# A change to a kernel

A Trainium2 kernel in Tile. Each change is traced through the code before it is run; then its result is given, and at the end why.

## The inputs

From the reference program:

~~~python
kernel_name = 'mk_seq_preln_d1_jaxref_r4_85541d'
_drawn_inputs = setup_inputs
def setup_inputs(seed: int=0):
    np.random.seed(seed)
    _w = jnp.asarray
    def _L0_attn_setup():
        import jax, jax.numpy as jnp
        import numpy as np
        B, T, D, H = (64, 128, 256, 256)
        key = jax.random.key(seed)
        k1, k2, k3 = jax.random.split(key, 3)
        scale = 0.02
        return {'x': jax.random.normal(k1, (B, T, D), dtype=jnp.float32), 'Wi': jax.random.normal(k2, (H, D), dtype=jnp.float32) * scale, 'bi': jnp.zeros((H,), dtype=jnp.float32), 'Wh': jax.random.normal(k3, (H, H), dtype=jnp.float32) * scale, 'bh': jnp.zeros((H,), dtype=jnp.float32)}
    _L0_attn_in = _L0_attn_setup()
    def _L0_ffn_setup():
        import jax, jax.numpy as jnp
        import numpy as np
        B, T, D = (4, 512, 256)
        H, DH, E, SEL = (8, 64, 5, 2)
        def _topk_mask(logits, k):
            _, idx = jax.lax.top_k(logits, k)
            return jnp.sum(jax.nn.one_hot(idx, logits.shape[-1], dtype=logits.dtype), axis=-2)
        key = jax.random.key(seed)
        ks = jax.random.split(key, 7)
        s = 0.02
        x = jax.random.normal(ks[0], (B, T, D), dtype=jnp.float32)
        Wq = jax.random.normal(ks[1], (D, H * DH), dtype=jnp.float32) * s
        Wk = jax.random.normal(ks[2], (D, H * DH), dtype=jnp.float32) * s
        Ws = jax.random.normal(ks[3], (D, H * E), dtype=jnp.float32) * s
        Wd = jax.random.normal(ks[4], (D, H * E), dtype=jnp.float32) * s
        Wv = jax.random.normal(ks[5], (E, D, DH), dtype=jnp.float32) * s
        Wo = jax.random.normal(ks[6], (E, DH, D), dtype=jnp.float32) * s
        return {'x': x, 'Wq': Wq, 'Wk': Wk, 'Ws': Ws, 'Wd': Wd, 'Wv': Wv, 'Wo': Wo}
    _L0_ffn_in = _L0_ffn_setup()
    _d = {'L0_attn_x': _L0_attn_in['x'], 'L0_attn_Wi': _L0_attn_in['Wi'], 'L0_attn_bi': _L0_attn_in['bi'], 'L0_attn_Wh': _L0_attn_in['Wh'], 'L0_attn_bh': _L0_attn_in['bh'], 'L0_ffn_Wq': _L0_ffn_in['Wq'], 'L0_ffn_Wk': _L0_ffn_in['Wk'], 'L0_ffn_Ws': _L0_ffn_in['Ws'], 'L0_ffn_Wd': _L0_ffn_in['Wd'], 'L0_ffn_Wv': _L0_ffn_in['Wv'], 'L0_ffn_Wo': _L0_ffn_in['Wo']}
    _x0 = _d['L0_attn_x']
    _d['L0_attn_x'] = jax.random.normal(jax.random.fold_in(jax.random.key(seed), 1), (2, 2048, 256), dtype=_x0.dtype)
    del _x0
    return _d
def setup_inputs(seed=0):
    import zlib
    import numpy as np
    out = dict(_drawn_inputs(seed))
    spreads = {'L0_attn_bi': (0.0, 0.1), 'L0_attn_bh': (0.0, 0.1)}
    factors = {'L0_ffn_Wq': 8.0,
     'L0_ffn_Wk': 8.0,
     'L0_ffn_Ws': 7.448,
     'L0_ffn_Wd': 5.795,
     'L0_ffn_Wv': 2.752,
     'L0_ffn_Wo': 2.773}
    for name, (base, spread) in spreads.items():
        noise = np.random.default_rng([zlib.crc32(name.encode()), seed]).standard_normal(out[name].shape)
        drawn = base * np.exp(spread * noise) if base else spread * noise
        out[name] = jnp.asarray(drawn.astype(out[name].dtype))
    for name, factor in factors.items():
        out[name] = (out[name] * factor).astype(out[name].dtype)
    return out
~~~

## The kernel

This version passes the check below. Parts that the changes do not touch are left out, as marked.

~~~python
from contextlib import ExitStack
import concourse.bass as bass
import concourse.tile as tile
from concourse import mybir
from concourse.masks import make_identity
from concourse._compat import with_exitstack
F32 = mybir.dt.float32
I32 = mybir.dt.int32
AF = mybir.ActivationFunctionType
ALU = mybir.AluOpType
AX = mybir.AxisListType
P = 128
EPS = 1e-5
PSUM = bass.MemoryType.PSUM
# ... lines 15 to 30 left out
):
    nc = tc.nc
    B, T, D = x.shape
    E, _, DH = Wv.shape
    H = Wq.shape[1] // DH
    KC = D // P
    NCH = T // P
    NP = H // 2
    QB = 512
    NQ = T // QB
    QS = QB // P
    ED = E * DH
    HE = H * E
    SCALE = float(DH) ** -0.5
    const = ctx.enter_context(tc.tile_pool(name="const", bufs=1))
    keep = ctx.enter_context(tc.tile_pool(name="keep", bufs=1))
    rw = ctx.enter_context(ExitStack())
    rconst = rw.enter_context(tc.tile_pool(name="rconst", bufs=1))
    xt = []
    for c in range(NCH):
        t = rconst.tile([P, B, D], F32, tag=f"x{c}", name=f"x{c}")
        xt.append(t)
    dram = ctx.enter_context(tc.tile_pool(name="dram", bufs=1, space=bass.MemoryType.DRAM))
    x1d = dram.tile([NCH, P, B, D], F32, name="x1d")
    xvd = dram.tile([B, NCH // 4, P, 4, DH, E], F32, name="xvd")
    def load_x(c):
        nc.sync.dma_start(
            out=xt[c], in_=x.rearrange("b (n s) d -> s n b d", s=NCH)[c]
        )
    load_x(0)
    wi = rconst.tile([P, KC, D], F32, name="wi")
    wh = rconst.tile([P, KC, D], F32, name="wh")
    bias = rconst.tile([P, 2, KC], F32, name="bias")
# ... lines 64 to 66 left out
    with nc.allow_non_contiguous_dma(reason="two columns of biases"):
        nc.scalar.dma_start(out=bias[:, 0, :], in_=bi.rearrange("(c p) -> p c", p=P))
        nc.scalar.dma_start(out=bias[:, 1, :], in_=bh.rearrange("(c p) -> p c", p=P))
    nc.vector.tensor_tensor(bsum, bias[:, 0, :], bias[:, 1, :], ALU.add)
    ident = const.tile([P, P], F32, name="ident")
    make_identity(nc, ident)
    for c in range(1, NCH):
        load_x(c)
    wsd = const.tile([P, KC, 2 * HE], F32, name="wsd")
    nc.scalar.dma_start(out=wsd[:, :, 0:HE], in_=Ws.rearrange("(c p) g -> p c g", p=P))
    nc.scalar.dma_start(out=wsd[:, :, HE:], in_=Wd.rearrange("(c p) g -> p c g", p=P))
    wq = const.tile([P, KC, H * DH], F32, name="wq")
    wk = const.tile([P, KC, H * DH], F32, name="wk")
    wv = const.tile([P, KC, E, DH], F32, name="wv")
    wo = const.tile([P, (ED + P - 1) // P, D], F32, name="wo")
    nc.sync.dma_start(out=wq, in_=Wq.rearrange("(c p) h -> p c h", p=P))
    nc.sync.dma_start(out=wk, in_=Wk.rearrange("(c p) h -> p c h", p=P))
    for kc in range(KC):
        nc.sync.dma_start(
            out=wv[:, kc], in_=Wv[:, kc * P : (kc + 1) * P, :].rearrange("e p k -> p e k")
        )
    wo_rows = Wo.rearrange("e k d -> (e k) d")
    o_chunks = [(i, min(P, ED - i)) for i in range(0, ED, P)]
    for i, (r0, n) in enumerate(o_chunks):
        nc.sync.dma_start(out=wo[0:n, i, :], in_=wo_rows[r0 : r0 + n, :])
    fold = const.tile([P, DH], F32, name="fold")
    nc.vector.tensor_tensor(fold, ident[:, 0:DH], ident[:, DH:P], ALU.add)
    ones32 = const.tile([P, 32], F32, name="ones32")
    nc.vector.memset(ones32, 1.0)
# ... lines 96 to 138 stand in the diff
    xi = rst.tile([P, KC, S, B, NS], F32, name="xi")
    hs = rst.tile([P, KC, S, B, NS], F32, name="hs")
    ends = rst.tile([P, KC, B, NS + 1], F32, name="ends")
# ... lines 142 to 155 stand in the diff
                    nc.tensor.transpose(
                        tp[:, kc, b, :], xn[:, b, kc * P : (kc + 1) * P], ident
# ... lines 158 to 163 stand in the diff
                    nc.tensor.matmul(
                        px.rearrange("p b n -> p (b n)"),
                        lhsT=wi[:, kc, mc * P : (mc + 1) * P],
                        rhs=xnT[:, kc].rearrange("p b n -> p (b n)"),
                        start=kc == 0,
                        stop=kc == KC - 1,
                    )
# ... lines 171 to 176 stand in the diff
    ) as ps_h, tc.tile_pool(name="ps_c", bufs=1, space=PSUM) as ps_c:
        def run(nm, from_zero, keep_states):
            prev = None if from_zero else (lambda kc, b: ends[:, kc, b, 0:NS])
            for s in range(S):
                dst = {}
                if keep_states:
                    h = hs[:, :, s]
                elif s == S - 1:
                    h = ends[:, :, :, 1:]
                else:
                    h = sp.tile([P, KC, B, NS], F32, tag="h", name=f"h{nm}_{s}")
                for b in range(B):
                    if prev is None:
                        for mc in range(KC):
                            nc.scalar.activation(h[:, mc, b, :], xi[:, mc, s, b, :], AF.Tanh)
                        continue
                    ph = [
                        ps_h.tile([P, NS], F32, tag=f"ph{b}_{mc}", name=f"ph{nm}_{s}_{b}_{mc}")
                        for mc in range(KC)
                    ]
                    pre = sp.tile([P, KC, NS], F32, tag=f"pre{b}", name=f"pre{nm}_{s}_{b}")
                    for mc in range(KC):
# ... lines 199 to 206 left out
                        nc.vector.tensor_tensor(
                            pre[:, mc, :], ph[mc], xi[:, mc, s, b, :], ALU.add
# ... lines 209 to 212 left out
        run("b", False, True)
        N = KC * B * NS
        off = sp.tile([P, KC, B, NS], F32, tag="off", bufs=1, name="off")
        nc.vector.tensor_tensor(off, hs[:, :, S - 1], ends[:, :, :, 1:], ALU.subtract)
        good = sp.tile([P, KC, B, NS], F32, tag="good", bufs=1, name="good")
        nc.vector.tensor_scalar(good, off, TOL, None, ALU.is_le)
        nc.vector.scalar_tensor_tensor(good, off, -TOL, good, ALU.is_ge, ALU.mult)
        count = sp.tile([P, 1], F32, tag="count", bufs=1, name="count")
        nc.vector.tensor_reduce(count, good.rearrange("p c b n -> p (c b n)"), AX.X, ALU.add)
        pc = ps_c.tile([1, 1], F32, tag="pc", name="pc")
        nc.tensor.matmul(pc, lhsT=count, rhs=ones, start=True, stop=True)
        again = sp.tile([1, 1], I32, tag="again", bufs=1, name="again")
        nc.vector.tensor_scalar(again, pc, float(P * N) - 0.5, None, ALU.is_lt)
        flag = nc.values_load(again[0:1, 0:1], min_val=0, max_val=1)
        with tc.If(flag > 0):
# ... lines 228 to 317 stand in the diff
    ps_s = att.enter_context(tc.tile_pool(name="ps_s", bufs=2, space=PSUM))
    ps_o = att.enter_context(tc.tile_pool(name="ps_o", bufs=2, space=PSUM))
    ps_m = att.enter_context(tc.tile_pool(name="ps_m", bufs=2, space=PSUM))
    def misc(shape, nm):
        return ps_m.tile(shape, F32, tag="m", name=nm)
    heads = [(b, h) for b in range(B) for h in range(H)]
    units = [(i, n) for i in range(len(heads)) for n in range(NQ)]
    NT = len(units) * U_T
    k_of, v_of, q_of, xq_of, y_of = {}, {}, {}, {}, {}
    ring, part_of, low_of, o_of, es_of = {}, {}, {}, {}, {}
    HC = NCH // 2
    R = 32
    def keys(i, part):
        b, h = heads[i]
        if part == 0:
# ... lines 333 to 339 stand in the diff
                nc.tensor.matmul(
                    pk[g * R : (g + 1) * R],
                    lhsT=wk[:, kc, d0 : d0 + R],
                    rhs=xc[:, kc, c0 // 2 : (c0 + HC) // 2, o, :],
                    start=kc == 0,
                    stop=kc == KC - 1,
                    tile_position=(0, g * R),
                )
        nc.scalar.copy(k_of[i][:, c0 // 2 : (c0 + HC) // 2, :], pk)
    def queries(i, part):
        b, h = heads[i]
        pq = misc([P, QB], f"pq{i}_{part}")
        for kc in range(KC):
            for g in range(4):
                n, d0 = 2 * part + g // 2, h * DH + g % 2 * R
# ... lines 355 to 361 stand in the diff
                )
        q = ap.tile([P, QB], F32, tag="q", name=f"q{i}_{part}")
        qs = ap.tile([P, QB], F32, tag="qs", name=f"qs{i}_{part}")
        nc.scalar.mul(q, pq, -SCALE)
        nc.sync.dma_start(out=qs[0:DH, :], in_=q[DH:P, :])
        nc.sync.dma_start(out=qs[DH:P, :], in_=q[0:DH, :])
        q_of[i, 2 * part] = (q, qs)
        q_of[i, 2 * part + 1] = (qs, q)
    def experts(b, c):
        if c % 4 == 0:
            xq_of["x", b] = ap.tile([P, 4, DH, E], F32, tag="xw", bufs=1, name=f"xw{b}_{c}")
        pv = misc([P, E, DH], f"pv{b}_{c}")
# ... lines 374 to 380 stand in the diff
            )
        nc.scalar.copy(xq_of["x", b][:, c % 4], pv.rearrange("p e k -> p k e"))
        if c % 4 == 3:
            nc.sync.dma_start(out=xvd[b, c // 4], in_=xq_of["x", b])
    def fetch(i, part):
        xq = ap.tile([P, 4, DH, E], F32, tag="xq", bufs=1, name=f"xq{i}_{part}")
        nc.sync.dma_start(out=xq, in_=xvd[heads[i][0], part])
        xq_of[i, part] = xq
    def mix(i, part):
# ... lines 390 to 398 stand in the diff
    def mix_sum(i, part):
        pr = xq_of.pop(("p", i, part))
        nc.vector.tensor_reduce(v_of[i][:, 4 * part : 4 * part + 4, :], pr, AX.X, ALU.add)
    def scores(t):
        i, n = units[t // HC]
        c = t % HC
        ss = ps_s.tile([P, 2, QB], F32, tag="s", name=f"s{t}")
        for g in range(4):
            for o in range(2):
                half = slice(o * DH, (o + 1) * DH)
                nc.tensor.matmul(
                    ss[g * R : (g + 1) * R, o, :],
                    lhsT=k_of[i][half, c, g * R : (g + 1) * R],
                    rhs=q_of[i, n][o][half, :],
                    start=True,
# ... lines 414 to 417 left out
    def stage(t, ss):
        u, c = t // HC, t % HC
        if c == 0:
            part_of[u] = ap.tile([P, HC], F32, tag="part", name=f"part{u}")
        p = ap.tile([P, 2, QB], F32, tag="p", bufs=RING, name=f"p{t}")
        nc.vector.tensor_scalar(
            p, ss, 1.0, None, ALU.mult, ALU.min, accum_out=part_of[u][:, c : c + 1]
        )
        ring[t] = p
        if c == HC - 1:
            one = ap.tile([P, 1], F32, tag="one", name=f"one{u}")
            nc.vector.tensor_reduce(one, part_of.pop(u), AX.X, ALU.min)
            part_of["one", u] = one
    def turn_low(u):
        pl = misc([P, P], f"pl{u}")
        nc.tensor.transpose(pl, part_of.pop(("one", u)).to_broadcast([P, P]), ident)
        part_of["pl", u] = pl
    def spread_low(u):
        low_of[u] = ap.tile([P, 1], F32, tag="low", name=f"low{u}")
        nc.vector.tensor_reduce(low_of[u], part_of.pop(("pl", u)), AX.X, ALU.min)
    def exponential(t):
        nc.scalar.activation(ring[t], ring[t], AF.Exp, scale=-1.0, bias=low_of[t // HC])
    def add_up(t):
# ... lines 441 to 443 left out
        if c == 1:
            es_of[u] = ap.tile([P, 2, QB], F32, tag="es", name=f"es{u}")
        nc.gpsimd.tensor_tensor(
            es_of[u], ring[t], ring[t - 1] if c == 1 else es_of[u], ALU.add
        )
    def products(t):
        u, c = t // HC, t % HC
        i, _ = units[u]
        if c == 0:
            o_of[u] = ps_o.tile([P, QB], F32, tag="o", name=f"o{u}")
# ... lines 454 to 463 left out
        ring.pop(t)
    def take(u):
        os = ap.tile([P, QB], F32, tag="os", bufs=1, name=f"os{u}")
        nc.scalar.copy(os, o_of.pop(u))
        o_of["s", u] = os
    def close(u):
        i, n = units[u]
        b, h = heads[i]
        os, es = o_of.pop(("s", u)), es_of.pop(u)
        pc = misc([P, QB], f"pc{u}")
        po = pc[:, 0 : QS * DH].rearrange("p (s k) -> p s k", k=DH)
        pd = pc[:, QS * DH : QS * (DH + R)]
        pt = pc[:, QS * (DH + R) :]
        pr = pt.rearrange("p (s r) -> p s r", r=R)[:, :, 0]
        for s in range(QS):
            nc.tensor.matmul(
                po[:, s, :], lhsT=os[:, s * P : (s + 1) * P], rhs=fold, start=True, stop=True
            )
        eq = es.rearrange("p o (s g r) -> p o g s r", g=4, r=R)
        for o in range(2):
            for g in range(4):
                nc.tensor.matmul(
                    pd[g * R : (g + 1) * R, :],
                    lhsT=ones32,
                    rhs=eq[:, o, g],
                    start=o == 0,
                    stop=o == 1,
                    tile_position=(0, g * R),
                )
        nc.vector.transpose(pt, pd)
        nc.vector.tensor_scalar(
# ... lines 495 to 501 stand in the diff
        )
        if h == 0:
            y_of[b, n] = ap.tile([P, QS, E, DH], F32, tag="y", bufs=NQ, name=f"y{b}_{n}")
        y = y_of[b, n]
        my = y if h == 0 else ap.tile([P, QS, E, DH], F32, tag="pro", bufs=1, name=f"pro{u}")
        nc.vector.tensor_tensor(
            my,
            po.unsqueeze(2).to_broadcast([P, QS, E, DH]),
            mr.unsqueeze(3).to_broadcast([P, QS, E, DH]),
            ALU.mult,
        )
        o_of["p", u] = (y, my)
    def gather(u):
# ... lines 515 to 520 stand in the diff
        py = misc([P, len(o_chunks), P], f"py{b}_{c}")
        for k, (r0, m) in enumerate(o_chunks):
            nc.tensor.transpose(py[0:m, k, :], yf[:, r0 : r0 + m], ident)
        yT = ap.tile([P, len(o_chunks), P], F32, tag="yT", bufs=1, name=f"yT{b}_{c}")
        full = sum(m == P for _, m in o_chunks)
        nc.scalar.copy(yT[:, 0:full, :], py[:, 0:full, :])
        for k, (r0, m) in enumerate(o_chunks):
            if m < P:
                nc.scalar.copy(yT[0:m, k, :], py[0:m, k, :])
        z = ap.tile([P, D], F32, tag="z", name=f"z{b}_{c}")
        nc.sync.dma_start(out=z, in_=x1d[c, :, b, :])
        yT_of[b, c] = (yT, z)
    def project_out(b, c):
        yT, z = yT_of.pop((b, c))
        pz = misc([P, D], f"pz{b}_{c}")
        for k, (r0, m) in enumerate(o_chunks):
# ... lines 537 to 539 left out
                rhs=wo[0:m, k, :],
                start=k == 0,
                stop=k == len(o_chunks) - 1,
            )
        nc.vector.tensor_tensor(z, pz, z, ALU.add)
        nc.sync.dma_start(out=out[b].rearrange("(n s) d -> s n d", s=NCH)[c], in_=z)
    first, before, behind = {}, {}, {}
    def at(table, T, f, *a):
        table.setdefault(T, []).append(lambda: f(*a))
    H_T = NQ * U_T
    for i, (b, h) in enumerate(heads):
        T0 = i * H_T
        if i > 0:
            at(before, T0 - 2 * U_T + 1, keys, i, 0)
# ... lines 554 to 568 stand in the diff
        at(first, T1, turn_low, u)
        at(before, T1, spread_low, u)
        at(before, T1 + LAG, take, u)
        at(before, T1 + LAG + 1, close, u)
        at(behind, T1 + LAG + 2, gather, u)
        if h == H - 1:
            for s in range(QS):
                at(behind, T1 + LAG + 3 + s, turn_out, b, n * QS + s)
                at(before, T1 + LAG + 4 + s, project_out, b, n * QS + s)
    with tc.manual_schedule():
# ... lines 579 to 586 stand in the diff
            old = [t for t in (2 * (T - LAG), 2 * (T - LAG) + 1) if 0 <= t < 2 * NT]
            for t in exp:
                exponential(t)
                add_up(t)
            for t in new:
                ss = scores(t)
                stage(t, ss)
            for t in old:
                products(t)
            for f in first.pop(T, []):
                f()
            for f in before.pop(T, []):
                f()
# ... lines 600 to 613 stand in the diff
    gd = dram.tile([P, NCH, B, 2 * HE], F32, name="gd")
    with tc.If(flag > 0):
        with tc.tile_pool(name="rows", bufs=1) as rows, tc.tile_pool(
            name="row2", bufs=2
# ... lines 618 to 625 stand in the diff
                    wqk = rows.tile([P, 2, KC, DH], F32, tag="wqk", name=f"wqk{b}")
                    gv = rows.tile([P, NCH, E], F32, tag="gv", name=f"gv{b}")
                    gm = rows.tile([P, NCH, E], F32, tag="gm", name=f"gm{b}")
                    for j, W in enumerate((Wq, Wk)):
                        nc.sync.dma_start(
                            out=wqk[:, j],
                            in_=W.rearrange("(c p) h -> p c h", p=P)[:, :, bass.ds(h * DH, DH)],
                        )
                    with nc.allow_non_contiguous_dma(reason="gates of one head"):
                        nc.sync.dma_start(out=gv, in_=gd[:, :, b, bass.ds(h * E, E)])
                        nc.sync.dma_start(out=gm, in_=gd[:, :, b, bass.ds(h * E + HE, E)])
                    va = rows.tile([P, NCH, DH], F32, tag="va", name=f"va{b}")
                    for part in range(4):
                        xa = rows.tile([P, 4, DH, E], F32, tag="xa", name=f"xa{b}_{part}")
                        nc.sync.dma_start(out=xa, in_=xvd[b, part])
                        pa = rows.tile([P, 4, DH, E], F32, tag="pa", name=f"pa{b}_{part}")
                        w = gv[:, 4 * part : 4 * part + 4, :]
                        nc.vector.tensor_tensor(
                            pa, xa, w.unsqueeze(2).to_broadcast([P, 4, DH, E]), ALU.mult
                        )
                        nc.vector.tensor_reduce(
                            va[:, 4 * part : 4 * part + 4, :], pa, AX.X, ALU.add
                        )
                    qk = rows.tile([DH, 2, NQ * QB], F32, tag="qk", name=f"qk{b}")
                    for j, f in enumerate((SCALE, 1.0)):
                        for n in range(NQ):
                            pj = ps_b.tile([DH, QB], F32, tag="pj", name=f"pj{b}_{j}_{n}")
                            for kc in range(KC):
# ... lines 654 to 660 stand in the diff
                            nc.scalar.mul(qk[:, j, n * QB : (n + 1) * QB], pj, f)
                    for c in range(NCH):
                        sa = ps_a.tile([P, NQ * QB], F32, tag="sa", name=f"sa{b}_{c}")
                        for n in range(NQ):
                            nc.tensor.matmul(
                                sa[:, n * QB : (n + 1) * QB],
                                lhsT=qk[:, 0, c * P : (c + 1) * P],
                                rhs=qk[:, 1, n * QB : (n + 1) * QB],
                                start=True,
                                stop=True,
                            )
                        ma = row2.tile([P, 1], F32, tag="ma", name=f"ma{b}_{c}")
                        nc.vector.tensor_reduce(ma, sa, AX.X, ALU.max)
                        na = row2.tile([P, 1], F32, tag="na", name=f"na{b}_{c}")
                        nc.vector.tensor_scalar(na, ma, -1.0, None, ALU.mult)
                        ea = row2.tile([P, NQ * QB], F32, tag="ea", name=f"ea{b}_{c}")
                        nc.scalar.activation(ea, sa, AF.Exp, bias=na)
                        da = row2.tile([P, 1], F32, tag="da", name=f"da{b}_{c}")
                        nc.vector.tensor_reduce(da, ea, AX.X, ALU.add)
                        oa = ps_a.tile([P, DH], F32, tag="oa", name=f"oa{b}_{c}")
                        for j in range(NCH):
                            pt = ps_b.tile([P, P], F32, tag="pj", name=f"pt{b}_{c}_{j}")
                            nc.tensor.transpose(pt, ea[:, j * P : (j + 1) * P], ident)
                            eT = row2.tile([P, P], F32, tag="eT", name=f"eT{b}_{c}_{j}")
                            nc.scalar.copy(eT, pt)
                            nc.tensor.matmul(
# ... lines 687 to 690 left out
                                stop=j == NCH - 1,
# ... lines 692 to 694 left out
                        mra = row2.tile([P, E], F32, tag="mra", name=f"mra{b}_{c}")
                        nc.vector.tensor_scalar(mra, gm[:, c, :], ra, None, ALU.mult)
                        pra = row2.tile([P, E, DH], F32, tag="pra", name=f"pra{b}_{c}")
                        nc.vector.tensor_tensor(
                            pra,
                            oa.unsqueeze(1).to_broadcast([P, E, DH]),
                            mra.unsqueeze(2).to_broadcast([P, E, DH]),
                            ALU.mult,
                        )
                        nc.vector.tensor_tensor(ya[:, c], ya[:, c], pra, ALU.add)
                for c in range(NCH):
# ... lines 706 to 708 left out
                    za = row2.tile([P, D], F32, tag="za", name=f"za{b}_{c}")
                    nc.sync.dma_start(out=za, in_=x1d[c, :, b, :])
                    for k, (r0, m) in enumerate(o_chunks):
                        nc.tensor.transpose(pya[0:m, k, :], yf[:, r0 : r0 + m], ident)
                        nc.scalar.copy(yTa[0:m, k, :], pya[0:m, k, :])
                    pza = ps_a.tile([P, D], F32, tag="oa", name=f"pza{b}_{c}")
                    for k, (r0, m) in enumerate(o_chunks):
# ... lines 716 to 722 left out
                    nc.vector.tensor_tensor(za, pza, za, ALU.add)
                    nc.sync.dma_start(out=out[b].rearrange("(n s) d -> s n d", s=NCH)[c], in_=za)
# ... lines 725 to 736 left out
):
# ... lines 738 to 740 left out
    ins = {
        "x": L0_attn_x,
        "WiT": np.asarray(L0_attn_Wi).T,
        "bi": L0_attn_bi,
        "WhT": np.asarray(L0_attn_Wh).T,
# ... lines 746 to 766 left out
~~~

## The check

Each version is built for the chip and then run in the instruction-level simulator with its race detector on. The run must end, and the outputs must be finite and agree with the reference within bounds. A version can fail by a data race, a semaphore race, a deadlock, NaN or inf, wrong values, a read of memory that it has not written, or a refusal by the build. The simulator fills memory that was never written with NaN and refuses most reads of bytes that still belong to an earlier tile. Tile gives a tile its slot at its first write; tiles of one tag take their slots in the order in which the code first writes them, while other ready work may be reordered; a deadlock over slots is found when the kernel is built. The race detector takes semaphore waits and drains, with what follows from them, as order. Queue order serves between TensorE's matmuls and transposes, except in the row-tile case below; on another engine it does not order a compute instruction's write after an earlier compute instruction's read, whatever the distance. It also counts as data races, when nothing orders them, two engines on one PSUM bank and 32-partition quadrant, reads included; two matmuls from different row tiles of one tiling mode into one bank and quadrant; and two Pool instructions in which different Q7 cores both read or both write the same 16 partitions, the cores being counted from each operand's start partition. A wait on an engine's compute instruction covers its earlier compute instructions. Most reads of SBUF or PSUM bytes last written under another tensor's name are refused, padding included.

## Change 1, to the kernel above

~~~diff
--- before.py
+++ after.py
@@ -96,43 +96,36 @@
     unit = const.tile([P, 1], F32, name="unit")
     nc.vector.memset(unit, 1.0)
     den_low = const.tile([P, B * H * NQ], F32, name="den_low")
-    lower = const.tile([P, E, E], F32, name="lower")
-    nc.vector.memset(lower, 0.0)
-    for e in range(1, E):
-        nc.vector.memset(lower[:, e, 0:e], 1.0)
-    xn2T = keep.tile([P, KC, B, T], F32, name="xn2T")
-    gates_all = keep.tile([P, NCH, B, 2 * HE], F32, name="gates_all")
-    gates = [gates_all[:, c] for c in range(NCH)]
-    def layer_norm(pool, dst, src, nm):
-        st = pool.tile([P, B, 6], F32, tag="ln_st", name=f"st{nm}")
-        mv = pool.tile([P, B, 2], F32, tag="ln_mv", name=f"mv{nm}")
-        for b in range(B):
-            nc.vector.bn_stats(st[:, b, :], src[:, b, :])
-            nc.vector.bn_aggr(mv[:, b, :], st[:, b, :])
-        v = pool.tile([P, B], F32, tag="ln_v", name=f"v{nm}")
-        nc.vector.tensor_scalar(v, mv[:, :, 1], EPS, None, ALU.add)
-        half = pool.tile([P, B], I32, tag="ln_i", name=f"i{nm}")
-        nc.vector.tensor_scalar(half, v.bitcast(I32), 1, None, ALU.logical_shift_right)
-        y = pool.tile([P, B], I32, tag="ln_y", name=f"y{nm}")
-        nc.vector.tensor_scalar(y, half, -1.0, float(0x5F3759DF), ALU.mult, ALU.add)
-        y = y.bitcast(F32)
-        for n in range(4):
-            a = pool.tile([P, B], F32, tag="ln_a", name=f"a{nm}_{n}")
+    xT_of = [keep.tile([P, KC, T], F32, name=f"xT{b}") for b in range(B)]
+    gates_of = [keep.tile([P, NCH, 2 * HE], F32, name=f"gates{b}") for b in range(B)]
+    gl_of = {}
+    def new_logits(b, k):
+        gl_of[b, k] = keep.tile([P, NCH // 2, 2 * HE], F32, tag=f"gl{k}", name=f"gl{b}_{k}")
+    def stats(dst, src):
+        nc.vector.bn_stats(dst[0], src)
+        nc.vector.bn_aggr(dst[1], dst[0])
+    def roots(pool, var, n, nm):
+        got = {}
+        def begin():
+            v = pool.tile([P, n], F32, tag="rt_v", name=f"v{nm}")
+            nc.vector.tensor_scalar(v, var, EPS, None, ALU.add)
+            half = pool.tile([P, n], I32, tag="rt_i", name=f"i{nm}")
+            nc.vector.tensor_scalar(half, v.bitcast(I32), 1, None, ALU.logical_shift_right)
+            y = pool.tile([P, n], I32, tag="rt_y", name=f"y{nm}")
+            nc.vector.tensor_scalar(y, half, -1.0, float(0x5F3759DF), ALU.mult, ALU.add)
+            got["v"], got["y"] = v, y.bitcast(F32)
+        def better(k):
+            v, y = got["v"], got["y"]
+            a = pool.tile([P, n], F32, tag="rt_a", name=f"a{nm}_{k}")
             nc.vector.scalar_tensor_tensor(a, y, -0.5, y, ALU.mult, ALU.mult)
-            h = pool.tile([P, B], F32, tag="ln_h", name=f"h{nm}_{n}")
+            h = pool.tile([P, n], F32, tag="rt_h", name=f"h{nm}_{k}")
             nc.vector.tensor_tensor(h, a, v, ALU.mult)
-            z = pool.tile([P, B], F32, tag="ln_z", name=f"z{nm}_{n}")
+            z = pool.tile([P, n], F32, tag="rt_z" if k < 3 else "rt_r", name=f"z{nm}_{k}")
             nc.vector.scalar_tensor_tensor(z, h, 1.5, y, ALU.add, ALU.mult)
-            y = z
-        for b in range(B):
-            nc.vector.tensor_scalar(
-                dst[:, b, :],
-                src[:, b, :],
-                mv[:, b, 0:1],
-                y[:, b : b + 1],
-                ALU.subtract,
-                ALU.mult,
-            )
+            got["y"] = z
+        return got, [begin] + [lambda k=k: better(k) for k in range(4)]
+    def offset(dst, mean, root):
+        nc.vector.scalar_tensor_tensor(dst, mean, -1.0, root, ALU.mult, ALU.mult)
     S = NCH
     NS = P
     rst = rw.enter_context(tc.tile_pool(name="rst", bufs=1))
@@ -142,14 +135,52 @@
     ones = rst.tile([P, 1], F32, name="ones")
     nc.vector.memset(ends, 0.0)
     nc.vector.memset(ones, 1.0)
+    GRP = 4
     with tc.tile_pool(name="prep", bufs=2) as pp, tc.tile_pool(
-        name="lna", bufs=3
+        name="lna", bufs=2
     ) as lnp, tc.tile_pool(name="ps_xi", bufs=4, space=PSUM) as ps_xi, tc.tile_pool(
-        name="ps_t", bufs=2, space=PSUM
-    ) as ps_t:
-        for c in range(NCH):
-            xn = pp.tile([P, B, D], F32, tag="xn", name=f"xn{c}")
-            layer_norm(lnp, xn, xt[c], f"a{c}")
+        name="ps_t", bufs=3, space=PSUM
+    ) as ps_t, tc.manual_schedule():
+        norm_of, made = {}, {}
+        def measure(g):
+            st = lnp.tile([P, GRP, B, 6], F32, tag="st", name=f"sta{g}")
+            mv = lnp.tile([P, GRP, B, 2], F32, tag="mv", name=f"mva{g}")
+            for j in range(GRP):
+                for b in range(B):
+                    stats((st[:, j, b, :], mv[:, j, b, :]), xt[g * GRP + j][:, b, :])
+            mvf = mv.rearrange("p j b t -> p (j b) t")
+            got, ops = roots(lnp, mvf[:, :, 1], GRP * B, f"a{g}")
+            for f in ops:
+                f()
+            nb = lnp.tile([P, GRP * B], F32, tag="nb", name=f"nba{g}")
+            offset(nb, mvf[:, :, 0], got["y"])
+            norm_of[g] = (mv, got["y"], nb)
+        def norm_in(c):
+            mv, r, nb = norm_of[c // GRP]
+            j = c % GRP
+            xn = pp.tile([P, B, D], F32, tag="xn", bufs=3, name=f"xn{c}")
+            for b in range(B):
+                k = j * B + b
+                if b == 0:
+                    nc.scalar.activation(
+                        xn[:, b, :],
+                        xt[c][:, b, :],
+                        AF.Identity,
+                        scale=r[:, k : k + 1],
+                        bias=nb[:, k : k + 1],
+                    )
+                else:
+                    nc.gpsimd.tensor_scalar(
+                        xn[:, b, :],
+                        xt[c][:, b, :],
+                        r[:, k : k + 1],
+                        nb[:, k : k + 1],
+                        ALU.mult,
+                        ALU.add,
+                    )
+            made[c] = xn
+        def turn_in(c):
+            xn = made.pop(c)
             tp = ps_t.tile([P, KC, B, P], F32, tag="tp", name=f"tpa{c}")
             for kc in range(KC):
                 for b in range(B):
@@ -158,6 +189,9 @@
                     )
             xnT = pp.tile([P, KC, B, P], F32, tag="xnT", name=f"xnT{c}")
             nc.vector.tensor_copy(xnT, tp)
+            made["T", c] = xnT
+        def project_in(c):
+            xnT = made.pop(("T", c))
             for mc in range(KC):
                 px = ps_xi.tile([P, B, P], F32, tag="px", name=f"px{c}_{mc}")
                 for kc in range(KC):
@@ -171,6 +205,16 @@
                 nc.scalar.activation(
                     xi[:, mc, c], px, AF.Identity, bias=bsum[:, mc : mc + 1]
                 )
+        measure(0)
+        for c in range(NCH + 2):
+            if c < NCH:
+                if c % GRP == 1 and c // GRP + 1 < NCH // GRP:
+                    measure(c // GRP + 1)
+                norm_in(c)
+            if 1 <= c < NCH + 1:
+                turn_in(c - 1)
+            if c >= 2:
+                project_in(c - 2)
     TOL = 4 * 2.0**-23
     with tc.tile_pool(name="step", bufs=3) as sp, tc.tile_pool(
         name="ps_h", bufs=1, space=PSUM
@@ -228,90 +272,113 @@
             with tc.For_i(0, NS - 2, 1):
                 nc.vector.tensor_copy(ends[:, :, :, 1:], hs[:, :, S - 1])
                 run("c", False, True)
+    HN = NCH // 2
+    base = const.tile([P, E], F32, name="base")
+    for e in range(E):
+        nc.gpsimd.memset(base[:, e : e + 1], float(E - 1 - e))
+    def choose(pool, scratch, b, c0, nm):
+        G = 8 * 2 * H
+        got = {}
+        def pair(d):
+            if d == 1:
+                got[0] = pool.tile([P, G, E], F32, tag="rank", bufs=1, name=f"rank{nm}")
+            rank = got[0]
+            if d == 1:
+                nc.scalar.copy(rank, base.unsqueeze(1).to_broadcast([P, G, E]))
+            g = gl_of[b, c0 // HN].rearrange("p c (g e) -> p (c g) e", e=E)
+            w = E - d
+            above = scratch([P, G, w], f"ge{nm}_{d}")
+            nc.vector.tensor_tensor(above, g[:, :, 0:w], g[:, :, d:], ALU.is_ge)
+            nc.vector.tensor_tensor(rank[:, :, d:], rank[:, :, d:], above, ALU.add)
+            nc.vector.tensor_tensor(rank[:, :, 0:w], rank[:, :, 0:w], above, ALU.subtract)
+        def settle():
+            sg = scratch([P, 8, HE], f"sg{nm}")
+            nc.scalar.activation(sg, gl_of[b, c0 // HN][:, :, 0:HE], AF.Sigmoid)
+            gt = gates_of[b][:, c0 : c0 + 8, :]
+            nc.vector.tensor_scalar(
+                gt.rearrange("p c (g e) -> p (c g) e", e=E), got[0], 1.5, None, ALU.is_lt
+            )
+            nc.vector.tensor_tensor(gt[:, :, 0:HE], gt[:, :, 0:HE], sg, ALU.mult)
+        return [lambda d=d: pair(d) for d in range(1, E)] + [settle]
     with tc.tile_pool(name="rnn", bufs=2) as rp, tc.tile_pool(
-        name="ln", bufs=3
-    ) as lnp, tc.tile_pool(name="ps_tb", bufs=2, space=PSUM) as ps_t, tc.tile_pool(
+        name="ln", bufs=2
+    ) as lnp, tc.tile_pool(name="ps_tb", bufs=3, space=PSUM) as ps_t, tc.tile_pool(
         name="ps_g", bufs=2, space=PSUM
-    ) as ps_g:
-        def after(c):
-            x1 = xt[c]
-            xn = rp.tile([P, B, D], F32, tag="xn2", name=f"xn2_{c}")
-            gl = rp.tile([P, B, 2 * HE], F32, tag="gl", name=f"gl{c}")
-            def residual():
-                tp = ps_t.tile([P, B, KC, P], F32, tag="tp", name=f"tpb{c}")
-                for b in range(B):
-                    for kc in range(KC):
-                        nc.tensor.transpose(
-                            tp[:, b, kc, :],
-                            hs[:, kc, c, b, :],
-                            ident,
-                        )
-                nc.vector.tensor_tensor(
-                    x1, x1, tp.rearrange("p b c d -> p b (c d)"), ALU.add
+    ) as ps_g, tc.manual_schedule():
+        mv2 = lnp.tile([P, NCH, 2], F32, tag="mv2", bufs=1, name="mv2")
+        root_of, x2_of = {}, {}
+        def residual(c):
+            tp = ps_t.tile([P, B, KC, P], F32, tag="tp", name=f"tpb{c}")
+            for b in range(B):
+                for kc in range(KC):
+                    nc.tensor.transpose(tp[:, b, kc, :], hs[:, kc, c, b, :], ident)
+            nc.vector.tensor_tensor(
+                xt[c], xt[c], tp.rearrange("p b c d -> p b (c d)"), ALU.add
+            )
+            nc.sync.dma_start(out=x1d[c], in_=xt[c])
+            st = lnp.tile([P, 6], F32, tag="st2", name=f"stb{c}")
+            stats((st, mv2[:, c, :]), xt[c][:, 0, :])
+        def root(k):
+            m = mv2[:, k * HN : (k + 1) * HN, :]
+            got, ops = roots(lnp, m[:, :, 1], HN, f"b{k}")
+            for f in ops:
+                f()
+            nb = lnp.tile([P, HN], F32, tag="nb2", name=f"nbb{k}")
+            offset(nb, m[:, :, 0], got["y"])
+            root_of[k] = (got["y"], nb)
+        def norm(c):
+            r, nb = root_of[c // HN]
+            k = c % HN
+            xn = rp.tile([P, D], F32, tag="xn2", bufs=4, name=f"xn2_{c}")
+            if c % 2:
+                nc.scalar.activation(
+                    xn, xt[c][:, 0, :], AF.Identity, scale=r[:, k : k + 1], bias=nb[:, k : k + 1]
                 )
-                nc.sync.dma_start(out=x1d[c], in_=x1)
-            def norm():
-                layer_norm(lnp, xn, x1, f"b{c}")
-            def turn():
-                tp = ps_t.tile([P, KC, B, P], F32, tag="tp", name=f"tpc{c}")
-                for kc in range(KC):
-                    for b in range(B):
-                        nc.tensor.transpose(
-                            tp[:, kc, b, :], xn[:, b, kc * P : (kc + 1) * P], ident
-                        )
-                nc.vector.tensor_copy(xn2T[:, :, :, c * P : (c + 1) * P], tp)
-            def logits():
-                pg = ps_g.tile([P, B, 2 * HE], F32, tag="pg", name=f"pg{c}")
-                for b in range(B):
-                    for kc in range(KC):
-                        nc.tensor.matmul(
-                            pg[:, b, :],
-                            lhsT=xn2T[:, kc, b, c * P : (c + 1) * P],
-                            rhs=wsd[:, kc, :],
-                            start=kc == 0,
-                            stop=kc == KC - 1,
-                        )
-                nc.vector.tensor_copy(gl, pg)
-            def choose():
-                G = B * 2 * H
-                g = gl.rearrange("p b (h e) -> p (b h) e", e=E)
-                other = g.unsqueeze(2).to_broadcast([P, G, E, E])
-                own = g.unsqueeze(3).to_broadcast([P, G, E, E])
-                gt = rp.tile([P, G, E, E], F32, tag="gt", bufs=1, name=f"gt{c}")
-                eq = rp.tile([P, G, E, E], F32, tag="eq", bufs=1, name=f"eq{c}")
-                nc.vector.tensor_tensor(gt, other, own, ALU.is_gt)
-                nc.vector.tensor_tensor(eq, other, own, ALU.is_equal)
-                eqf = eq.rearrange("p g e f -> p g (e f)")
-                nc.vector.tensor_tensor(
-                    eqf,
-                    eqf,
-                    lower.rearrange("p e f -> p (e f)").unsqueeze(1).to_broadcast([P, G, E * E]),
-                    ALU.mult,
+            else:
+                nc.gpsimd.tensor_scalar(
+                    xn, xt[c][:, 0, :], r[:, k : k + 1], nb[:, k : k + 1], ALU.mult, ALU.add
                 )
-                nc.vector.tensor_tensor(gt, gt, eq, ALU.add)
-                rank = rp.tile([P, G, E], F32, tag="rank", name=f"rank{c}")
-                nc.vector.tensor_reduce(rank, gt, AX.X, ALU.add)
-                nc.vector.tensor_scalar(
-                    gates[c].rearrange("p b (h e) -> p (b h) e", e=E),
-                    rank,
-                    1.5,
-                    None,
-                    ALU.is_lt,
+            x2_of[c] = xn
+        def turn(c):
+            xn = x2_of.pop(c)
+            tp = ps_t.tile([P, KC, P], F32, tag="tp", name=f"tpc{c}")
+            for kc in range(KC):
+                nc.tensor.transpose(tp[:, kc, :], xn[:, kc * P : (kc + 1) * P], ident)
+            nc.scalar.copy(xT_of[0][:, :, c * P : (c + 1) * P], tp)
+        def logits(c):
+            if c % HN == 0:
+                new_logits(0, c // HN)
+            pg = ps_g.tile([P, 2 * HE], F32, tag="pg", name=f"pg{c}")
+            for kc in range(KC):
+                nc.tensor.matmul(
+                    pg,
+                    lhsT=xT_of[0][:, kc, c * P : (c + 1) * P],
+                    rhs=wsd[:, kc, :],
+                    start=kc == 0,
+                    stop=kc == KC - 1,
                 )
-                sg = rp.tile([P, B, HE], F32, tag="sg", name=f"sg{c}")
-                nc.scalar.activation(sg, gl[:, :, 0:HE], AF.Sigmoid)
-                nc.vector.tensor_tensor(
-                    gates[c][:, :, 0:HE], gates[c][:, :, 0:HE], sg, ALU.mult
-                )
-            return [residual, norm, turn, logits, choose]
+            nc.scalar.copy(gl_of[0, c // HN][:, c % HN, :], pg)
         for c in range(NCH):
-            for f in after(c):
-                f()
+            residual(c)
+            if c % HN == HN - 1:
+                root(c // HN)
+            if c >= HN:
+                norm(c - HN)
+                if c - HN >= 1:
+                    turn(c - HN - 1)
+                if c - HN >= 2:
+                    logits(c - HN - 2)
+        for c in range(NCH - HN, NCH + 2):
+            if c < NCH:
+                norm(c)
+            if c - 1 < NCH:
+                turn(c - 1)
+            logits(c - 2)
     rw.close()
     U_T = NCH // 4
     LE = U_T + 1
     LAG = U_T + 2
-    RING = 2 * (LAG + 1) + 2
+    RING = 2 * (LAG + 1) + 1
     TINY = 2.0**-60
     att = ctx.enter_context(ExitStack())
     ap = att.enter_context(tc.tile_pool(name="attn", bufs=2))
@@ -333,7 +400,7 @@
             k_of[i] = ap.tile([P, HC, P], F32, tag="k", name=f"k{i}")
         pk = misc([P, HC // 2, P], f"pk{i}_{part}")
         c0 = part * HC
-        xc = xn2T[:, :, b, :].rearrange("p k (c o n) -> p k c o n", o=2, n=P)
+        xc = xT_of[b].rearrange("p k (c o n) -> p k c o n", o=2, n=P)
         for kc in range(KC):
             for g in range(4):
                 o, d0 = g // 2, h * DH + g % 2 * R
@@ -355,7 +422,7 @@
                 nc.tensor.matmul(
                     pq[g * R : (g + 1) * R, :],
                     lhsT=wq[:, kc, d0 : d0 + R],
-                    rhs=xn2T[:, kc, b, n * QB : (n + 1) * QB],
+                    rhs=xT_of[b][:, kc, n * QB : (n + 1) * QB],
                     start=kc == 0,
                     stop=kc == KC - 1,
                     tile_position=(0, g * R),
@@ -374,7 +441,7 @@
         for kc in range(KC):
             nc.tensor.matmul(
                 pv.rearrange("p e k -> p (e k)"),
-                lhsT=xn2T[:, kc, b, c * P : (c + 1) * P],
+                lhsT=xT_of[b][:, kc, c * P : (c + 1) * P],
                 rhs=wv[:, kc].rearrange("p e k -> p (e k)"),
                 start=kc == 0,
                 stop=kc == KC - 1,
@@ -390,9 +457,10 @@
         b, h = heads[i]
         if part == 0:
             v_of[i] = ap.tile([P, NCH, DH], F32, tag="v", name=f"v{i}")
-        w = gates_all[:, 4 * part : 4 * part + 4, b, h * E : (h + 1) * E]
+        w = gates_of[b][:, 4 * part : 4 * part + 4, h * E : (h + 1) * E]
         pr = ap.tile([P, 4, DH, E], F32, tag="pr", bufs=1, name=f"pr{i}_{part}")
-        nc.vector.tensor_tensor(
+        eng = nc.vector if i > 0 else nc.gpsimd
+        eng.tensor_tensor(
             pr, xq_of.pop((i, part)), w.unsqueeze(2).to_broadcast([P, 4, DH, E]), ALU.mult
         )
         xq_of["p", i, part] = pr
@@ -495,7 +563,7 @@
             pr, pr, TINY, None, ALU.max, ALU.min, accum_out=den_low[:, u : u + 1]
         )
         nc.vector.reciprocal(pr, pr)
-        mask = gates_all[:, n * QS : (n + 1) * QS, b, HE + h * E : HE + (h + 1) * E]
+        mask = gates_of[b][:, n * QS : (n + 1) * QS, HE + h * E : HE + (h + 1) * E]
         mr = ap.tile([P, QS, E], F32, tag="mr", name=f"mr{u}")
         nc.vector.tensor_tensor(
             mr, mask, pr.unsqueeze(2).to_broadcast([P, QS, E]), ALU.mult
@@ -515,6 +583,50 @@
         y, pr = o_of.pop(("p", u))
         if y is not pr:
             nc.vector.tensor_tensor(y, y, pr, ALU.add)
+    mv2 = ap.tile([P, NCH, 2], F32, tag="mv2", bufs=1, name="mv2b")
+    later_of = {}
+    def x_fetch(c, nm):
+        xs = ap.tile([P, D], F32, tag="xs", name=f"xs{nm}{c}")
+        nc.sync.dma_start(out=xs, in_=x1d[c, :, 1, :])
+        later_of[nm, c] = xs
+    def x_stats(c):
+        st = ap.tile([P, 6], F32, tag="st2", name=f"st2_{c}")
+        stats((st, mv2[:, c, :]), later_of.pop(("m", c)))
+    root_got, root_ops = roots(ap, mv2[:, :, 1], NCH, "c")
+    def x_offset():
+        nb = ap.tile([P, NCH], F32, tag="nb2", bufs=1, name="nb2b")
+        offset(nb, mv2[:, :, 0], root_got["y"])
+        root_got["nb"] = nb
+    def x_norm(c):
+        xs = later_of.pop(("n", c))
+        xn = ap.tile([P, D], F32, tag="xn2", name=f"xn2b_{c}")
+        nc.scalar.activation(
+            xn,
+            xs,
+            AF.Identity,
+            scale=root_got["y"][:, c : c + 1],
+            bias=root_got["nb"][:, c : c + 1],
+        )
+        later_of["x", c] = xn
+    def x_turn(c):
+        xn = later_of.pop(("x", c))
+        tp = misc([P, KC, P], f"tpd{c}")
+        for kc in range(KC):
+            nc.tensor.transpose(tp[:, kc, :], xn[:, kc * P : (kc + 1) * P], ident)
+        nc.scalar.copy(xT_of[1][:, :, c * P : (c + 1) * P], tp)
+    def x_logits(c):
+        if c % HN == 0:
+            new_logits(1, c // HN)
+        pg = misc([P, 2 * HE], f"pgb{c}")
+        for kc in range(KC):
+            nc.tensor.matmul(
+                pg,
+                lhsT=xT_of[1][:, kc, c * P : (c + 1) * P],
+                rhs=wsd[:, kc, :],
+                start=kc == 0,
+                stop=kc == KC - 1,
+            )
+        nc.scalar.copy(gl_of[1, c // HN][:, c % HN, :], pg)
     yT_of = {}
     def turn_out(b, c):
         yf = y_of[b, c // QS][:, c % QS].rearrange("p e k -> p (e k)")
@@ -554,15 +666,32 @@
             at(before, T0 - 2 * U_T + 3, queries, i, 0)
             at(before, T0 - U_T + 1, keys, i, 1)
         at(before, T0 + 1, queries, i, 1)
+        if i == 0:
+            for c in range(NCH):
+                at(behind, c // 4, experts, 0, c)
+            for j, f in enumerate(choose(ap, misc, 0, HN, "a1")):
+                at(before, j // 3, f)
         for part in range(4):
             T = T0 + U_T * (part - 3) if i > 0 else T0 + part
             D1 = i > 0
-            at(behind if D1 else before, T - 1 if D1 else T, fetch, i, part)
-            at(behind, T + D1, mix, i, part)
-            at(behind if D1 else before, T + 1 + D1, mix_sum, i, part)
+            at(behind, T - 1 if D1 else T + 2, fetch, i, part)
+            at(behind, T + 1 if D1 else T + 3, mix, i, part)
+            at(behind, T + 2 if D1 else T + 4, mix_sum, i, part)
         if h == H - 3 and b + 1 < B:
             for c in range(NCH):
                 at(behind, T0 + c, experts, b + 1, c)
+    for c in range(NCH):
+        at(behind, 8 + c, x_fetch, c, "m")
+        at(behind, 10 + c, x_stats, c)
+        at(behind, 30 + 2 * c, x_fetch, c, "n")
+        at(before, 32 + 2 * c, x_norm, c)
+        at(behind, 33 + 2 * c, x_turn, c)
+        at(behind, 34 + 2 * c, x_logits, c)
+    for j, f in enumerate(root_ops + [x_offset]):
+        at(behind, 27 + j // 2, f)
+    for k in range(2):
+        for j, f in enumerate(choose(ap, misc, 1, k * HN, f"b{k}")):
+            at(behind, 51 + 16 * k + j, f)
     for u, (i, n) in enumerate(units):
         b, h = heads[i]
         T1 = (u + 1) * U_T
@@ -579,8 +708,8 @@
         keys(0, 0)
         queries(0, 0)
         keys(0, 1)
-        for c in range(NCH):
-            experts(0, c)
+        for f in choose(ap, misc, 0, 0, "a0"):
+            f()
         for T in range(NT + LAG + U_T + 5):
             new = [t for t in (2 * T, 2 * T + 1) if T < NT]
             exp = [t for t in (2 * (T - LE), 2 * (T - LE) + 1) if 0 <= t < 2 * NT]
@@ -600,14 +729,13 @@
             for f in behind.pop(T, []):
                 f()
         assert not first and not before and not behind
-    last = att.enter_context(tc.tile_pool(name="last", bufs=1))
-    worst = last.tile([P, 1], F32, name="worst")
+    worst = ap.tile([P, 1], F32, tag="one", name="worst")
     nc.vector.tensor_reduce(worst, den_low, AX.X, ALU.min)
-    low = last.tile([P, 1], F32, name="low_den")
+    low = ap.tile([P, 1], F32, tag="low", name="low_den")
     nc.vector.tensor_scalar(low, worst, TINY, None, ALU.is_le)
     pf = ps_m.tile([1, 1], F32, tag="m", name="pf")
     nc.tensor.matmul(pf, lhsT=low, rhs=unit, start=True, stop=True)
-    redo = last.tile([1, 1], I32, name="redo")
+    redo = ap.tile([1, 1], I32, tag="one", name="redo")
     nc.vector.tensor_scalar(redo, pf, 0.5, None, ALU.is_gt)
     flag = nc.values_load(redo[0:1, 0:1], min_val=0, max_val=1)
     att.close()
@@ -618,8 +746,8 @@
         ) as row2, tc.tile_pool(name="ps_a", bufs=1, space=PSUM) as ps_a, tc.tile_pool(
             name="ps_b", bufs=2, space=PSUM
         ) as ps_b:
-            nc.sync.dma_start(out=gd, in_=gates_all)
             for b in range(B):
+                nc.sync.dma_start(out=gd[:, :, b, :], in_=gates_of[b])
                 ya = rows.tile([P, NCH, E, DH], F32, tag="ya", name=f"ya{b}")
                 nc.vector.memset(ya, 0.0)
                 with tc.For_i(0, H, 1) as h:
@@ -654,7 +782,7 @@
                                 nc.tensor.matmul(
                                     pj,
                                     lhsT=wqk[:, j, kc, :],
-                                    rhs=xn2T[:, kc, b, n * QB : (n + 1) * QB],
+                                    rhs=xT_of[b][:, kc, n * QB : (n + 1) * QB],
                                     start=kc == 0,
                                     stop=kc == KC - 1,
                                 )
~~~

### Trace

1. Hunks in order.
- Constants and helpers: `lower`, `xn2T`, `gates_all`, `layer_norm` go. `xT_of`, `gates_of`, keep tags `gl0`/`gl1`, `stats`, `roots`, `offset` come.
- Prep: `measure`, `norm_in`, `turn_in`, `project_in`, pipelined under `manual_schedule`; tags st, mv, rt_*, nb, xn, xnT; `ps_t` bufs 3.
- After the recurrence: `base`, `choose`, and a batch-0-only `residual`/`root`/`norm`/`turn`/`logits` chain.
- RING goes from 16 to 15.
- Reads of `xn2T` and `gates_all` become `xT_of[b]` and `gates_of[b]`. `mix` for i = 0 runs on Pool.
- Batch-1 work (`x_fetch` to `x_logits`) moves into attention.
- Schedule table: `experts(0, c)`, `choose`, and `fetch`/`mix`/`mix_sum` of head 0 get new times.
- Tail: `worst`, `low`, `redo` take ap tags. In the fallback, `gd` is loaded per batch.

2. Sizes: NCH=16, HC=8, U_T=4, LAG=6, LE=5, H_T=16, NT=256, HN=8, HE=40.

3. Prep PSUM. `px` is 1 KiB, one bank, times 4. `tp` is 2·2·128·4 = 2048 B, one bank, times 3. That is 7 of 8. The rnn phase uses 3+2. c=0: `norm_in(0)` reads `norm_of[0]` from `measure(0)`. c=1: `measure(1)`, needed at c=4. c=13 gives 13//4+1 = 4, which is not < 4. At c=17 only `project_in(15)` runs. `norm_of[0]` (bufs 2) is last read at c=3, and `measure(2)` at c=5 takes its slots. Result `rt_r` also has two slots. Pool's `tensor_scalar` has only SBUF operands. This closes.

4. Does the affine form keep the value? `offset` gives -mean·r, and x·r + (-mean·r) is (x-mean)·r. The root has four Newton steps as before. Closed.

5. `choose`. `rank` starts at E-1-e, counting every later gate as a winner. For pair (i, i+d), `above`=1 adds 1 to the later rank and removes 1 from the earlier. A tie favours the lower index, as top_k does. The largest `above` is 128·4·4 = 2048 B, exactly one bank, fp32. Each Vector instruction has at most one PSUM input. `sg` is 1280 B. `base` is written by four-byte memsets on Pool before the copy. Closed.

6. Batch-0 chain. c=8 runs `norm(0)`, after `root(0)` at c=7. c=15 runs `root(1)`, `norm(7)`, `turn(6)`, `logits(5)`. The second loop starts at 8: `norm(8)`, `turn(7)`, `logits(6)`, and ends at 17 with `logits(15)`. `xn2` holds 4 slots with at most two live. Closed.

7. Is RING=15 enough? At T, `stage(2T+1)` precedes `products(2T-12)`, so 2T-12 to 2T+1 are live: 14 tiles. The slot reused by 2T+1 is that of 2T-14, consumed at T-1. Closed.

8. Attention space, near the limit, in bytes.
- const: 512+640+4096+4096+2560+3072+256+128+32+256+32 = 15680.
- keep: 32768+10240+5120 = 48128.
- attn: k 8192, q and qs 8192, xw, xq, pr 15360, v 8192, part, one, low 192, p 61440, es 8192, os 2048, mr 192, y 20480, pro 5120, yT 1536, z 2048, xs and xn2 4096, mv2, st2, nb2 256, seven rt tags 896, rank 2560, total 148992.
- The sum is 212800, against about 208 KiB, the usable figure in the Trainium skill's SBUF page. It fits narrowly, if no unseen tile adds more.

9. Batch-1 times. `x_stats(15)` is at 25; root ops run 27 to 29 with the offset at 29; `x_norm(0)` is at 32; `x_logits(7)` at 48; `choose` b0 at 51 to 55; `x_logits(15)` at 64; b1 at 67 to 71. `xs` for the second pass has fetches at 30+2c and norms at 32+2c, so two slots suffice. During statistics, `x_fetch(c)` is at 8+c and `x_stats(c)` at 10+c. At T=10, `x_stats(0)` is registered before `x_fetch(2)`, because c=0 comes first. Closed.

10. Experts for batch 1 begin at T0=80 (h=5, i=5), after `x_turn(15)` at 63. `gl_of[1,0]` takes `gl0` at T=34, after `choose` a0. Closed.

11. Head 0 and head 1 value loading. `fetch` writes tag `xq` with `bufs=1`, and `mix` writes tag `pr` with `bufs=1`. For i=0, T=part: `at(behind, ... T + 2, fetch ...)`, mix at T+3, sum at T+4. Fetches fall at 2,3,4,5, mixes at 3,4,5,6, sums at 4,5,6,7. For i=1, T0=16 and T = 16+4·(part-3), so part 0 has T=4: fetch at 3, mix at 5, sum at 6. Do the two heads interleave on one slot?

12. The fetch, mix and sum entries of the behind lists, in registration order (i=0 before i=1):
- T=2: fetch(0,0).
- T=3: mix(0,0), fetch(0,1), fetch(1,0).
- T=4: sum(0,0), mix(0,1), fetch(0,2).
- T=5: sum(0,1), mix(0,2), fetch(0,3), mix(1,0).
- T=6: sum(0,2), mix(0,3), sum(1,0).

The first-write order on `xq` is (0,0), (0,1), (1,0), (0,2), (0,3). On `pr` it is (0,0), (0,1), (0,2), (1,0), (0,3).

13. Fetch(1,0) needs the slot of (0,1), whose reader mix(0,1) comes a step later. By itself that can be met, since the DMA queue and Pool are different queues. Next, fetch(0,2) needs the slot of (1,0), released only by mix(1,0). Mix(1,0) writes `pr`, whose single slot goes first to (0,2) and is released only after sum(0,2). Sum(0,2) needs mix(0,2), which reads `xq` (0,2), the very tile that fetch(0,2) has yet to load. That is a closed cycle: fetch(0,2) → mix(1,0) → sum(0,2) → mix(0,2) → fetch(0,2).

14. Could reordering break it? Tiles of one tag are first written in code order, so both slot orders are fixed, and `manual_schedule` appears to keep the code's order besides. The two mixes are on different engines (Pool for i=0, Vector for i=1), which changes nothing, as the cycle is through slots. The old times had fetches of head 0 at before 0 to 3 and mix(0,3) at behind 3, registered ahead of fetch(1,0), so head 0 had finished with `xq` by then. The shift by two or three steps moved head 0 past head 1's unchanged time.

15. Remaining places. Experts(0,c) at c//4 store part p at T=p, before the fetch at p+2. Products of chunk 0 start at T=6, after the sum at 4. Gates of chunks 8 to 15 are ready at T=1, before mix(0,2). The tail's reuse of `one` and `low` has two slots each, with earlier users finished. The per-batch `gd` load matches `gates_of[b]` as [P, 16, 80].

16. Weighing: the arithmetic and the space sum close, the latter narrowly. The slot cycle over `xq` and `pr` between heads 0 and 1 holds on every schedule and is met when slots are assigned at the build. The forecast is a deadlock.

Verdict before the run: it deadlocks (chance of passing: 4 in 100).

### Result

The version deadlocked.

~~~text
DeadlockException: Deadlock detected!
Tile xq0_2_2483 (needed by I-2484, InstDMACopy from kernel.py::454) is waiting for a slot of tag 'xq' of pool 'attn' (bufs=1); all of that tag's slots are held by xq1_0_2451.
Tile s14_2562 (needed by I-2563, InstMatmult from kernel.py::477) is waiting for a slot of tag 's' of pool 'ps_s' (bufs=2); all of that tag's slots are held by s12_2523, s13_2534.
If the tiles on a line above must be live at the same time, raise bufs= for their tag or give some of them another tag.
  line 891, in kernel: with tile.TileContext(nc) as tc:
~~~

## Trying a fix

Steps 12 and 13 of the trace hold the fault: `xq0_2` waits for the single `xq` slot, held by `xq1_0`, while `mix(1, 0)` waits for `pr` behind part 2 of head 0. The `s14` line follows, since that Vector `mix` blocks later `stage` calls. Head 1's first part must start after head 0's last.

~~~diff
--- before.py
+++ after.py
@@ -675,7 +675,7 @@
             T = T0 + U_T * (part - 3) if i > 0 else T0 + part
             D1 = i > 0
-            at(behind, T - 1 if D1 else T + 2, fetch, i, part)
-            at(behind, T + 1 if D1 else T + 3, mix, i, part)
-            at(behind, T + 2 if D1 else T + 4, mix_sum, i, part)
+            at(behind, max(T - 1, 6) if D1 else T + 2, fetch, i, part)
+            at(behind, max(T + 1, 7) if D1 else T + 3, mix, i, part)
+            at(behind, max(T + 2, 8) if D1 else T + 4, mix_sum, i, part)
         if h == H - 3 and b + 1 < B:
             for c in range(NCH):
~~~

Only part 0 of head 1 moves: fetch 6, mix 7, sum 8. Registration puts them after `mix(0, 3)` at 6 and `sum(0, 3)` at 7, and `fetch(1, 1)` at 7 after `mix(1, 0)`. Each single slot is then free when reused, and the sum still precedes head 1's products at 22. No space is added. The risk is a fault that the deadlock hid, above all a race in the new batch-1 work. Chance of passing: 80 in 100.

The patched version passed the check.

The message names the wait on `xq` alone; the `pr` half of the cycle is read from the code, and the pass bears it out. The patched version was not run on a chip. The sentence that head 1's first part must start after head 0's last is stricter than the cycle demands: the parts must take `xq` and `pr` in one order, and where a sum and the next write of `pr` are both on Vector, the sum must stand first in the code. The patch is one way to have both. It cures the fault for the check by moving only part 0 of head 1. It gives up the placing of `fetch(1, 0)` among head 0's loads and keeps head 0's new times. The feared second fault, in batch 1, did not appear.

## Why change 1 failed

The rule that decides the case is in the statement of the check: tiles of one tag are first written in the order in which the code writes them. With `bufs=1` on both `xq` and `pr`, two heads must therefore use the two tags in the same order.

The passing kernel was protected by head 0's earlier times, with mix(0,3) registered ahead of fetch(1,0) at 3.

On a chip. The build stops while the instructions are being ordered, so no program exists and nothing reaches a chip.

The trace in hindsight. The forecast was right. Steps 11 to 13 decided it: they listed the fetch, mix and sum entries for T = 2 to 6 and gave the order of first writes on both tags.

One false item, step 1: "a batch-0-only `residual`". `residual` loops `for b in range(B)`, adds to both batches and stores all of `x1d[c]`; only its statistics and the later calls take batch 0. Nothing rested on it.

Step 8's sum recounts to 212800, narrowly within the limit of about 208 KiB, but it could not count any tile in unprinted lines; the patched version adds no tile, so its pass settles that doubt. That pass also bears out `RING` at 15 and the batch-1 times.

To carry over. When a change moves entries of a schedule table in time, list the first writes and last reads of each tag they use, across all the work that shares its slots. Check that no tile waits for a slot whose holder's last reader waits, directly or through another tag, for that same tile. Where one step passes data from one single-slot tag to another, both tags must be taken in the same order.
